# A change to a kernel

A Trainium2 kernel in raw Bass. Each change is traced through the code before it is run; then its result is given, and at the end why.

## The inputs

The reference program's inputs, by name, type and shape:

~~~text
x: float32 [64, 64, 256]
cond_8: float32 [64, 8]
L0_cond_W_base: float32 [256, 256]
L0_cond_b_base: float32 [256]
L0_cond_As: float32 [8, 16, 256]
L0_cond_Bs: float32 [8, 256, 16]
L0_ffn_gate_w: float32 [8, 256]
L0_ffn_w_gate: float32 [8, 256, 352]
L0_ffn_w_up: float32 [8, 256, 352]
L0_ffn_w_down: float32 [8, 352, 256]
L0_ffn_sw_gate: float32 [256, 704]
L0_ffn_sw_up: float32 [256, 704]
L0_ffn_sw_down: float32 [704, 256]
~~~

## The kernel

This version passes the check below. Parts that the changes do not touch are left out, as marked.

~~~python
from contextlib import ExitStack
import concourse.bass as bass
from concourse import mybir
F32 = mybir.dt.float32
F32R = mybir.dt.float32r
BF16 = mybir.dt.bfloat16
F16 = mybir.dt.float16
U16 = mybir.dt.uint16
I32 = mybir.dt.int32
ALU = mybir.AluOpType
ACT = mybir.ActivationFunctionType
AX = mybir.AxisListType
P = 128
TOPK = 2
LORA_SCALING = 2.0
ROUTED_SCALE = 2.5
def adaln_moe(nc, x, cond, w_base, b_base, lora_a, lora_b, gate_w, w_gate, w_up, w_down,
              sw_gate, sw_up, sw_down, out):
    NB, SEQ, D = x.shape
    E, RANK, _ = lora_a.shape
    F = w_gate.shape[2]
    FS = sw_gate.shape[1]
    T = NB * SEQ
    NT = T // P
    K = D // P
    ER = E * RANK
    DX = D + E
    FULL = F // P
    REST = F - FULL * P
    FC = FULL + 1
    NBLK = (TOPK * T + E * (P - 1)) // P
    NBLKP = NBLK + NBLK % 2
    GT = 512
    TG = GT // P
    HT = TG // 2
    NG = T // GT
    GB = GT // SEQ
    SFULL = FS // P
    HALF = FS - SFULL * P
    NC = SFULL + 1
    SW = 2 * FS
    NPG = 5
    NPRE = NPG * NC
    UE = NPRE
    UP = NPRE + NBLK
    TURN = 12
    WARM = 12
    RANK_AT, HOT_AT = 4, 9
    SOON = NT // 2
    N_HOT = 9
    def hot_tiles(u):
        first = [0]
        for w in range(HOT_AT, u + 1):
            first.append(min(first[-1] + (1, 3, 3, 3, 3, 1)[w % NC], NT))
        return range(first[-2], first[-1]) if u >= HOT_AT else range(0)
    LIST_AT = next(u for u in range(HOT_AT, NPRE) if NT - 1 in hot_tiles(u)) + 1
    assert K == 2 and ER == P and E == 8 and HALF == 64 and GT % SEQ == 0 and NG == 8 and NC == 6
    x_rows = x.rearrange("b s d -> (b s) d")
    out_rows = out.rearrange("b s d -> (b s) d")
    x1_dram = nc.dram_tensor("x1_halves", (T, 2 * D), U16, kind="Internal").ap()
    base_dram = nc.dram_tensor("base_rows", (NPG * GT, D), F32, kind="Internal").ap()
    y_dram = nc.dram_tensor("y_rows", (TOPK * T + NBLKP * P, D), F32, kind="Internal").ap()
    with ExitStack() as ctx:
        def sb(name, shape, dt=F32, where=ctx):
            return where.enter_context(nc.sbuf_tensor(name, shape, dt))
        def sem(name):
            return ctx.enter_context(nc.semaphore(name))
        bank = [ctx.enter_context(nc.psum_tensor(f"bank{i}", [P, 512], F32)) for i in range(8)]
# ... lines 69 to 75 left out
        sd_h = sb("sd_h", [P, NC, D], F32R)
# ... lines 77 to 80 left out
        sd_l = sb("sd_l", [P, NC, D], F32R)
# ... lines 82 to 90 left out
        gt_h = [sb(f"gt_h{i}", [P, GT], F32R) for i in range(2)]
# ... lines 92 to 116 left out
        GU, DN = K * 2 * F, FC * D
        REC = GU + DN
        HI, LO = 0, E * REC
        PAD = NT // 2
        R3 = [P, NT, E]
        def inside(what, at, shapes):
            with ExitStack() as own:
                sb(f"pad_{what}", [P, at], F32, own)
                return [sb(name, shape, dt, own) for name, shape, dt in shapes]
# ... lines 126 to 184 left out
        s_pool = sem("s_pool")
        s_raw, s_word, s_xsh, s_xsl = sem("s_raw"), sem("s_word"), sem("s_xsh"), sem("s_xsl")
        s_G, s_U, s_act, s_g, s_gh, s_gl = (sem(f"s_{n}") for n in ("G", "U", "act", "mul", "gh", "gl"))
        s_D, s_first, s_fin = sem("s_D"), sem("s_first"), sem("s_fin")
        s_res, s_base = sem("s_res"), sem("s_base")
        s_r, s_exp, s_exp_in = sem("s_r"), sem("s_exp"), sem("s_exp_in")
        s_mark, s_sums, s_rank = sem("s_mark"), sem("s_sums"), sem("s_rank")
        s_ids, s_hot, s_perm, s_routed, s_blk = sem("s_ids"), sem("s_hot"), sem("s_perm"), sem("s_routed"), sem("s_blk")
        s_row = [sem(f"s_row{i}") for i in range(3)]
        s_turn = [sem(f"s_turn{i}") for i in range(2)]
        s_rlo, s_rhi, s_rth, s_rtl, s_gT_e = sem("s_rlo"), sem("s_rhi"), sem("s_rth"), sem("s_rtl"), sem("s_gT_e")
        s_y = sem("s_y")
        s_sc = [sem(f"s_sc{i}") for i in range(4)]
        s_acc = [sem(f"s_acc{j}") for j in range(NG)]
        s_mix, s_emix, s_out = sem("s_mix"), sem("s_emix"), sem("s_out")
        block = ctx.enter_context(nc.Block())
        TX, MAIN, HB = bank[0:2], [bank[2], bank[3], bank[4], bank[6]], bank[5]
        G_B, U_B, Y_B = [bank[0], bank[2]], [bank[1], bank[3]], bank[4:6]
        RANK_B, PERM_B = bank[6], bank[7]
        IOTA_AT = (NT + 1) * E
        NB_AT = IOTA_AT + P + NBLKP
        assert NB_AT + E <= 512
        EG, EU, TB, YE = bank[0], bank[1], bank[2], bank[6:8]
        RT_B, TIE_AT = bank[7], NT * E
        RED_AT = TIE_AT + SOON * E
        MAX_AT = RED_AT + SOON
        assert MAX_AT + TG <= 512
        def known(i, below):
            return isinstance(i, int) and i < below
        def unit(j, c):
            return j * NC + c if j < NPG else UP + (j - NPG) * NC + c
        def n_up(u):
            if u < NPRE:
                return u + 1 - (u + 1) // NC
            if u < UP:
                return u + 1 - NPG
            return u + 1 - NPG - (u + 1 - UP) // NC
        def xs_of(j):
            return (j + NPG) % 2 if j < NPG else (1 if (j - NPG) % 2 == 0 else 2)
        def xs_before(j):
            return j - 1 if j == NPG else (j - 2 if j >= 2 and j != NPG + 1 else None)
        def three_pass(pe, o, lh, ll, rh, rl, start, stop, skip=False):
            pe.matmul(o, lh, rh, start=start, stop=False, skip_group_check=skip)
            pe.matmul(o, lh, rl, start=False, stop=False, skip_group_check=skip)
            return pe.matmul(o, ll, rh, start=False, stop=stop, skip_group_check=skip)
        def shared_part(i):
            if i < 2 * K:
                k, h = i // 2, i % 2
                return tuple(w[:, k, h * FS:(h + 1) * FS] for w in (sg_own, sg_h, sg_l))
            return tuple(w[:, (i - 4) * 3:(i - 4) * 3 + 3, :].rearrange("p c d -> p (c d)") for w in (sd_own, sd_h, sd_l))
        N_SPART = 6
        def routed_part(e, i):
            lo, rows_of = ((0, P), (2 * F, P), (GU, P), (GU + FULL * D, REST))[i]
            hi = (2 * F, 4 * F, GU + FULL * D, REC)[i]
            return (w_own[e][0:rows_of, lo:hi], w_all[0:rows_of, 0, e, lo:hi], w_all[0:rows_of, 1, e, lo:hi])
        N_PART = 4
        TURN_OF = [0, 1, 2, 3, 4, 5, 7, 6]
        @block.sync
        def _(sp):
            def load_x(i):
                if i >= 2:
                    sp.wait_ge(s_tx, 2 * (i - 1))
                sp.dma_start(xin[i % 2][:], x_rows[i * GT:(i + 1) * GT, :].rearrange("(t p) d -> p t d", p=P)
                             ).then_inc(s_xin[i % 2], 16)
            def load_shared_gu(k):
                for c, w in ((0, sw_gate), (SFULL * P, sw_up)):
                    sp.dma_start(sg_own[:, k, c:c + SFULL * P], w[k * P:(k + 1) * P, 0:SFULL * P]).then_inc(s_sraw[k], 16)
                for c, w in ((0, sw_gate), (HALF, sw_up)):
                    sp.dma_start(sg_own[:, k, 2 * SFULL * P + c:2 * SFULL * P + c + HALF],
                                 w[k * P:(k + 1) * P, SFULL * P:FS]).then_inc(s_sraw[k], 16)
            def load_shared_dn():
                sp.dma_start(sd_own[:, 0:SFULL, :], sw_down[0:SFULL * P, :].rearrange("(c p) d -> p c d", p=P)
                             ).then_inc(s_sraw[K], 16)
                for h in range(2):
                    sp.dma_start(sd_own[h * HALF:(h + 1) * HALF, SFULL, :], sw_down[SFULL * P:FS, :]).then_inc(s_sraw[K], 16)
            def load_expert(e):
                for w, c in ((w_gate, 0), (w_up, F)):
                    sp.dma_start(w_own[e][:, 0:GU].rearrange("p (k f) -> p k f", k=K)[:, :, c:c + F],
                                 w[e].rearrange("(k p) f -> p k f", p=P)).then_inc(s_wraw[e], 16)
                dn = w_own[e][:, GU:REC].rearrange("p (c d) -> p c d", c=FC)
                sp.dma_start(dn[:, 0:FULL, :], w_down[e][0:FULL * P, :].rearrange("(c p) d -> p c d", p=P)
                             ).then_inc(s_wraw[e], 16)
                sp.dma_start(dn[0:REST, FULL, :], w_down[e][FULL * P:F, :]).then_inc(s_wraw[e], 16)
            def store_x1(i):
                sp.wait_ge(s_half, 2 * (i + 1))
                sp.dma_start(x1_dram[i * GT:(i + 1) * GT, :].rearrange("(t p) d -> p t d", p=P), x1_half[i % 2][:]
                             ).then_inc(s_x1st[i % 2], 16)
            def load_raw(j, to):
                sp.wait_ge(s_x1st[j % 2], 16 * (j // 2 + 1))
                if 1 <= j <= NPG or j >= NPG + 2:
                    sp.wait_ge(s_xsh, 2 * j)
                sp.dma_start_transpose(to[:], x1_dram[j * GT:(j + 1) * GT, :]).then_inc(s_raw, 16)
            def turn_rows(i):
                sp.wait_ge(s_row[i % 3], 16 * (i // 3 + 1))
                if i >= 2:
                    sp.wait_ge(s_rlo, i - 1)
                    sp.wait_ge(s_rhi, i - 1)
                sp.dma_start_transpose(turned[i % 2][:], rows[i % 3][:]).then_inc(s_turn[i % 2], 16)
# ... lines 283 to 307 left out
            def load_res(j):
                if j >= 1:
                    sp.wait_ge(s_base, 16 * j)
                sp.dma_start(y_sb[:], x_rows[j * GT:(j + 1) * GT, :].rearrange("(t p) d -> p t d", p=P)).then_inc(s_res, 16)
            def store_base(j):
                sp.wait_ge(s_fin, 2 * (j + 1))
                sp.dma_start(base_dram[j * GT:(j + 1) * GT, :].rearrange("(t p) d -> p t d", p=P), y_sb[:]).then_inc(s_base, 16)
            load_expert(2)
# ... lines 316 to 338 left out
            def load_sums(j):
                start = base_dram if j < NPG else x_rows
                sp.dma_start(acc[j][:], start[j * GT:(j + 1) * GT, :].rearrange("(t p) d -> p t d", p=P)).then_inc(s_acc[j], 16)
                for c in range(TOPK):
                    r = c * T + j * GT
                    sp.dma_start(pick[c][j][:], y_dram[r:r + GT, :].rearrange("(t p) d -> p t d", p=P)).then_inc(s_acc[j], 16)
            def store_own(j):
                for h in range(2):
                    sp.wait_ge(s_fin, 2 * j + h + 1)
                    r = j * GT + h * 2 * P
                    sp.dma_start(out_rows[r:r + 2 * P, :].rearrange("(t p) d -> p t d", p=P), acc[j][:, 2 * h:2 * h + 2, :]
                                 ).then_inc(s_out, 16)
            def store_early(j):
                sp.wait_ge(s_emix, TOPK * TG * (j + 1))
                sp.dma_start(out_rows[j * GT:(j + 1) * GT, :].rearrange("(t p) d -> p t d", p=P), acc[j][:]).then_inc(s_out, 16)
            sp.wait_ge(s_D, UP)
            sp.wait_ge(s_base, 16 * NPG)
            load_raw(NPG + 1, raw_p)
            for i in range(4):
                sp.wait_ge(s_sc[i], 16 * ((NBLK - i + 3) // 4))
            load_sums(NPG)
            load_sums(0)
            load_sums(NPG + 1)
            load_sums(1)
            load_raw(NPG + 2, raw_p)
            load_sums(2)
            load_sums(NPG + 2)
            store_own(NPG)
            load_sums(3)
            store_early(0)
            load_sums(4)
            store_early(1)
            store_early(2)
            store_own(NPG + 1)
            store_early(3)
            store_early(4)
            last = NG - 1
            for n, (first, end) in enumerate(((0, 2), (2, 3), (3, 4))):
                sp.wait_ge(s_fin, 2 * last + n + 1)
                r = last * GT
                sp.dma_start(out_rows[r + first * P:r + end * P, :].rearrange("(t p) d -> p t d", p=P),
                             acc[last][:, first:end, :]).then_inc(s_out, 16)
            sp.wait_ge(s_out, 16 * (2 * (NG - NPG) + 1 + NPG))
        @block.gpsimd
        def _(pool):
            n_pool = [0]
            def link(ins):
                n_pool[0] += 1
                ins.then_inc(s_pool, 1)
                pool.wait_ge(s_pool, n_pool[0])
            pool.memset(spare[:], 0.0)
            link(pool.memset(ident[:], 1.0))
            pool.affine_select(out=ident[:], in_=ident[:], compare_op=ALU.is_equal, fill=0.0, base=0,
                               pattern=[[-1, P]], channel_multiplier=1).then_inc(s_ident, 1)
            small = dict(allow_small_or_imprecise_dtypes=True)
            pool.iota(down_e[:], pattern=[[-1, E]], base=E, channel_multiplier=0, **small)
            pool.iota(step128[:], pattern=[[P, NT]], base=0, channel_multiplier=0, **small)
# ... lines 396 to 409 left out
            def shared_low(i):
                own_ap, hi, lo = shared_part(i)
                pool.wait_ge(s_shi, i + 1)
                pool.tensor_tensor(lo, own_ap, hi.bitcast(F32), ALU.subtract).then_inc(s_slo, 1)
            def routed_low(e):
                for i in range(N_PART):
                    own_ap, hi, lo = routed_part(e, i)
                    pool.wait_ge(s_whi, TURN_OF[e] * N_PART + i + 1)
                    pool.tensor_tensor(lo, own_ap, hi.bitcast(F32), ALU.subtract).then_inc(s_wlo, 1)
            def split_low(j):
                b = xs_of(j)
                for k in range(K):
                    pool.wait_ge(s_xsh, 2 * j + k + 1)
                    pool.tensor_tensor(xs_l[b][:, k, :], xs_w[b][:, k, :], xs_h[b][:, k, :].bitcast(F32),
                                       ALU.subtract).then_inc(s_xsl, 1)
            def split_low_part(j, k, part):
                b, cols = xs_of(j), slice(part * P, (part + 1) * P)
                pool.wait_ge(s_xsh, 2 * j + k + 1)
                ins = pool.tensor_tensor(xs_l[b][:, k, cols], xs_w[b][:, k, cols], xs_h[b][:, k, cols].bitcast(F32),
                                         ALU.subtract)
                if part == 3:
                    ins.then_inc(s_xsl, 1)
# ... lines 432 to 459 left out
            def gather(i):
                if i >= 3:
                    pool.wait_ge(s_turn[(i - 3) % 2], 16 * ((i - 3) // 2 + 1))
                pool.indirect_dma_start(rows[i % 3][:], None, x1_dram,
                                        bass.IndirectOffsetOnAxis(ap=tok_i[:, i:i + 1], axis=0)
                                        ).then_inc(s_row[i % 3], 16)
            def scatter(i):
                pool.wait_ge(s_y, i + 1)
                pool.indirect_dma_start(y_dram, bass.IndirectOffsetOnAxis(ap=dst_i[:, i:i + 1], axis=0),
                                        y_sb[:, i % 4, :], None).then_inc(s_sc[i % 4], 16)
# ... lines 470 to 483 left out
        def _(pe):
            def turn_x(i):
                pe.wait_ge(s_xin[i % 2], 16 * (i // 2 + 1))
                if i >= 1:
                    pe.wait_ge(s_txl, 2 * i)
                for k in range(K):
                    for t in range(TG):
                        mm = pe.transpose(TX[k][:, t * P:(t + 1) * P], xin[i % 2][:, t, k * P:(k + 1) * P], ident[:])
                    mm.then_inc(s_tx, 1)
            def lora_in(i):
                h, lo = xt_h[i % 2], xt_l[i % 2]
                for k in range(K):
                    pe.wait_ge(s_txh, 2 * i + k + 1)
                    pe.matmul(HB[:, 0:GT], at_h[:, k, :], h[:, k, :], start=(k == 0), stop=False)
                    pe.matmul(HB[:, 0:GT], at_l[:, k, :], h[:, k, :], start=False, stop=False)
                for k in range(K):
                    pe.wait_ge(s_txl, 2 * i + k + 1)
                    mm = pe.matmul(HB[:, 0:GT], at_h[:, k, :], lo[:, k, :], start=False, stop=(k == K - 1))
                mm.then_inc(s_H, 1)
            def main(i, t):
                if i >= 1:
                    pe.wait_ge(s_x1, TG * (i - 1) + t + 1)
                for k in range(K):
                    three_pass(pe, MAIN[t][:, 0:DX], xt_h[i % 2][:, k, t * P:(t + 1) * P],
                               xt_l[i % 2][:, k, t * P:(t + 1) * P], wa_h[:, k, :], wa_l[:, k, :], k == 0, k == K - 1)
            def lora_out(i, t):
                if t == 0:
                    pe.wait_ge(s_hwl, i + 1)
                three_pass(pe, MAIN[t][:, 0:DX], hw_h[:, t * P:(t + 1) * P], hw_l[:, t * P:(t + 1) * P],
                           b_h[:], b_l[:], False, True, skip=True).then_inc(s_p, 1)
            pe.wait_ge(s_ident, 1)
            for _ in range(WARM):
                pe.transpose(bank[5][:, 0:P], ident[:], ident[:])
            pe.wait_ge(s_da, 16)
            for k in range(K):
                mm = pe.transpose(bank[7][:, k * P:(k + 1) * P], a_raw[:, k * P:(k + 1) * P], ident[:])
            mm.then_inc(s_aT, 1)
            pe.wait_ge(s_xfirst, 16)
            for t in range(TG):
                if t == HT:
                    pe.wait_ge(s_xin[0], 16)
                for k in range(K):
                    mm = pe.transpose(TX[k][:, t * P:(t + 1) * P], xin[0][:, t, k * P:(k + 1) * P], ident[:])
                    if t == TG - 1:
                        mm.then_inc(s_tx, 1)
            pe.wait_ge(s_dg, 16)
            for k in range(K):
# ... lines 531 to 541 left out
            for k in range(K):
                for o in range(K):
                    mm = pe.matmul(bank[2 + k][:, D:DX], base_raw[:, o, k * P:(k + 1) * P], gate_t[:, o * E:(o + 1) * E],
                                   start=(o == 0), stop=(o == K - 1))
                mm.then_inc(s_fold, 1)
            lora_in(0)
            pe.wait_ge(s_wal, K)
# ... lines 549 to 553 left out
            for o in range(K):
                mm = pe.matmul(bank[4][:, D:DX], b_raw[:, o, :], gate_t[:, o * E:(o + 1) * E], start=(o == 0), stop=(o == K - 1))
            mm.then_inc(s_fold, 1)
            for o in range(K):
                mm = pe.matmul(bank[6][:, 4 * E:5 * E], gate_t[:, K * E + o:K * E + o + 1].broadcast_to([P, P]),
                               gate_t[:, o * E:(o + 1) * E], start=(o == 0), stop=(o == K - 1))
            mm.then_inc(s_fold, 1)
            for i in range(NG):
                if i >= 1:
# ... lines 563 to 577 left out
                lora_out(i, 3)
            def into(to, j, col, ready):
                b, w = xs_of(j), slice(col * P, (col + 1) * P)
                for k in range(K):
                    mm = three_pass(pe, to[:, 0:GT], sg_h[:, k, w], sg_l[:, k, w], xs_h[b][:, k, :], xs_l[b][:, k, :],
                                    k == 0, k == K - 1)
                mm.then_inc(ready, 1)
            def gate(j, c):
                u = unit(j, c)
                if c == 0:
                    pe.wait_ge(s_xsl, K * (j + 1))
                if u == 0:
                    pe.wait_ge(s_slo, N_SPART)
                elif u == 1:
                    pe.wait_ge(s_x1, NT)
                elif u < NPRE or u > UP + 1:
                    if c == 1:
                        pe.wait_ge(s_gl, u - 1)
                    else:
                        pe.wait_ge(s_act, u - 1)
                into(G_B[c % 2], j, c if c < SFULL else 2 * SFULL, s_G)
            def up(j, c):
                u = unit(j, c)
                if c < SFULL:
                    if 2 <= u < NPRE or u > UP + 1:
                        pe.wait_ge(s_gl, u - 1)
                    into(U_B[c % 2], j, SFULL + c, s_U)
            def down(j, c):
                u, p = unit(j, c), c % 2
                pe.wait_ge(s_gl, u + 1)
                if c == 0 and j >= 1:
                    pe.wait_ge(s_fin, 2 * j)
                for t in range(TG):
                    to = Y_B[t // 2][:, (t % 2) * D:(t % 2 + 1) * D]
                    cols = slice(t * P, (t + 1) * P)
                    if c < SFULL:
                        mm = three_pass(pe, to, gt_h[p][:, cols], gt_l[p][:, cols], sd_h[:, c, :], sd_l[:, c, :],
                                        c == 0 and t % 2 == 0, False, skip=True)
                    else:
                        pe.matmul(to, gt_h[p][:, cols], sd_h[:, c, :], start=False, stop=False, skip_group_check=True)
                        mm = pe.matmul(to, gt_h[p][:, cols], sd_l[:, c, :], start=False, stop=True, skip_group_check=True)
                        if t == 1:
                            mm.then_inc(s_first, 1)
                mm.then_inc(s_D, 1)
            def rank():
                pe.wait_ge(s_const, 1)
                pe.wait_ge(s_sums, 1)
                W = (NT + 1) * E
                sums = upto_tile[(NT.bit_length() - 2) % 2]
                pe.matmul(RANK_B[:, 0:W], tri[:], mark[:, PAD:, :].rearrange("p t e -> p (t e)"),
                          start=True, stop=False)
                pe.matmul(RANK_B[:, 0:W], ones[:], sums[:, PAD - 1:, :].rearrange("p t e -> p (t e)"),
                          start=False, stop=True).then_inc(s_rank, 1)
            def permute(t):
                pe.wait_ge(s_hot, t + 1)
                for c in range(TOPK):
                    mm = pe.matmul(PERM_B[:, c * NBLKP:(c + 1) * NBLKP], row_hot[t % N_HOT][:, c, :], blk_hot[t % N_HOT][:, c, :],
                                   start=(t == 0 and c == 0), stop=(t == NT - 1), skip_group_check=True)
                mm.then_inc(s_perm, 1)
            order = [(j, c) for j in range(NG) for c in range(NC)]
            for u, (j, c) in enumerate(order[:NPRE]):
                gate(j, c)
                if u == RANK_AT + 1:
                    rank()
                if u >= 2:
                    down(*order[u - 2])
                for t in hot_tiles(u - 2):
                    permute(t)
                up(j, c)
            down(*order[NPRE - 2])
            pe.wait_ge(s_wlo, N_PART * E)
            pe.wait_ge(s_blk, 1)
            def expert_of(b):
                _, es = nc.values_load_multi_w_load_instructions(
                    blk_e[0:1, bass.ds(b, 1)], engines=[mybir.EngineType.PE], min_val=0, max_val=E - 1,
                    skip_runtime_bounds_check_because="VectorE clips them to E - 1", bass_reorder=False)
                return es[0]
            def e_turn_g(i):
                pe.wait_ge(s_g, i + (UE + 1))
                for c in range(FC):
                    n = P if c < FULL else REST
                    mm = pe.transpose(TB[0:n, c * P:(c + 1) * P], g[:, c * P:c * P + n], ident[:])
                mm.then_inc(s_gT_e, 1)
            def e_gate_up(i, par, e, following):
                pe.wait_ge(s_rtl, i + 1)
                e_next = e
                for to, c, ready in ((EG, 0, s_G), (EU, F, s_U)):
                    for k in range(K):
                        wh, wl = (w_all[:, h, bass.ds(e, 1), k * 2 * F + c:k * 2 * F + c + F]
                                  .rearrange("p e f -> p (e f)") for h in range(2))
                        mm = three_pass(pe, to[:, 0:F], rt_h[par][:, k * P:(k + 1) * P], rt_l[par][:, k * P:(k + 1) * P],
                                        wh, wl, k == 0, k == K - 1)
                    mm.then_inc(ready, 1)
                    if c == 0 and following is not None:
                        e_next = expert_of(following)
                return e_next
            def e_down(i, par, e):
                pe.wait_ge(s_gl, i + (UE + 1))
                if not known(i, 2):
                    pe.wait_ge(s_y, i - 1)
                for c in range(FC):
                    n = P if c < FULL else REST
                    cols = slice(c * P, (c + 1) * P)
                    both = w_all[0:n, :, bass.ds(e, 1), GU + c * D:GU + (c + 1) * D].rearrange("p h e d -> p h (e d)")
                    high = w_all[0:n, 0, bass.ds(e, 1), GU + c * D:GU + (c + 1) * D].rearrange("p e d -> p (e d)")
                    pe.matmul(YE[par][:, 0:2 * D].rearrange("p (h d) -> p h d", h=2), gt_h[par][0:n, cols], both,
                              start=(c == 0), stop=False, skip_group_check=True)
                    mm = pe.matmul(YE[par][:, 0:D], gt_l[par][0:n, cols], high, start=False, stop=(c == FC - 1),
                                   skip_group_check=True)
                mm.then_inc(s_D, 1)
            def e_step(i, par, e_prev, e, following):
                e_turn_g(i - 1)
                e_next = e_gate_up(i, par, e, following)
                e_down(i - 1, 1 - par, e_prev)
                return e_next
            kept = [pe.alloc_register(f"expert{n}") for n in range(2)]
            def keep(*es):
                for r, e in zip(kept, es):
                    pe.reg_mov(r, pe.to_reg(e))
            def as_kept():
                return [pe.snap(r, min_val=0, max_val=E - 1) for r in kept]
            before = expert_of(0)
            expert = e_gate_up(0, 0, before, 1)
            down(*order[NPRE - 1])
            keep(expert, e_step(1, 1, before, expert, 2))
            n_turns = (NBLK - 3) // TURN
            with pe.Fori(0, n_turns) as q:
                before, expert = as_kept()
                for s in range(TURN):
                    before, expert = expert, e_step(q * TURN + (2 + s), s % 2, before, expert, q * TURN + (3 + s))
                keep(before, expert)
            i = n_turns * TURN + 2
            before, expert = as_kept()
            for n in range(i, NBLK):
                before, expert = expert, e_step(n, n % 2, before, expert, None if n + 1 == NBLK else n + 1)
            e_turn_g(NBLK - 1)
            for v, (j, c) in enumerate(order[NPRE:]):
                gate(j, c)
                if v >= 2:
                    down(*order[NPRE + v - 2])
                if v == 0:
                    e_down(NBLK - 1, (NBLK - 1) % 2, before)
                up(j, c)
            for last in order[-2:]:
                down(*last)
        @block.scalar
        def _(sc):
            sc.dma_start(a_raw[:], lora_a.rearrange("e r c -> (e r) c")).then_inc(s_da, 16)
            sc.dma_start(cond_in[:], cond).then_inc(s_dcond, 16)
            sc.dma_start(g_raw[:], gate_w).then_inc(s_dg, 16)
            sc.dma_start(b_row[:], b_base.rearrange("(k p) -> k p", p=P)).then_inc(s_dc, 16)
            sc.wait_ge(s_ident, 1)
            sc.activation(spare[0:1, 2:3], ident[0:1, 0:1], ACT.Exp)
            sc.wait_ge(s_aT, 1)
            sc.copy(at_h[:].rearrange("p k r -> p (k r)"), bank[7][:, 0:K * P]).then_inc(s_ath, 1)
            def x_high(i):
                for k in range(K):
                    sc.wait_ge(s_tx, 2 * i + k + 1)
                    sc.copy(xt_h[i % 2][:, k, :], TX[k][:, 0:GT]).then_inc(s_txh, 1)
            def hw_high(i):
                sc.wait_ge(s_hw, i + 1)
                if i >= 1:
                    sc.wait_ge(s_p, TG * i)
                sc.copy(hw_h[:], HB[:, 0:GT]).then_inc(s_hwh, 1)
            def shared_high(i):
                sc.wait_ge(s_sraw[i // 2], 16 * (4, 4, 3)[i // 2])
                own_ap, hi, _ = shared_part(i)
                sc.copy(hi, own_ap).then_inc(s_shi, 1)
            def routed_high(e, i):
                if i == 0:
                    sc.wait_ge(s_wraw[e], 16 * 4)
                own_ap, hi, _ = routed_part(e, i)
                sc.copy(hi, own_ap).then_inc(s_whi, 1)
            def halves(i, h):
                sc.wait_ge(s_x1, TG * (i + 1))
                if i >= 2:
                    sc.wait_ge(s_x1st[i % 2], 16 * (i // 2))
                words = x1[i % 2][:].bitcast(U16).rearrange("p t (d h) -> p t d h", h=2)
                sc.copy(x1_half[i % 2][:, :, h * D:(h + 1) * D], words[:, :, 0:D, h]).then_inc(s_half, 1)
            def word(j, k, h):
                b, before = xs_of(j), xs_before(j)
                sc.wait_ge(s_raw, 16 * (j + 1))
                if before is not None:
                    sc.wait_ge(s_G, unit(before, NC - 1) + 1)
                words = xs_w[b][:, k, :].bitcast(U16).rearrange("p (t h) -> p t h", h=2)
                sc.copy(words[:, :, h], (raw if j <= NPG else raw_p)[:, 2 * h + k, :]).then_inc(s_word, 1)
            def split_high(j, k):
                b = xs_of(j)
                sc.wait_ge(s_word, 4 * j + 2 * k + 2)
                sc.copy(xs_h[b][:, k, :], xs_w[b][:, k, :]).then_inc(s_xsh, 1)
            def split(j, k):
                word(j, k, 0)
                word(j, k, 1)
                split_high(j, k)
            x_high(0)
            sc.wait_ge(s_gT, 1)
            sc.copy(gate_t[:], bank[6][:, 0:K * (E + 1)]).then_inc(s_gate, 1)
            sc.wait_ge(s_cT, 1)
            sc.copy(w_er[:], bank[7][:, K * P:K * P + NB]).then_inc(s_wer, 1)
            for k in range(K):
                sc.wait_ge(s_fold, k + 1)
                sc.copy(wa_h[:, k, :], bank[2 + k][:, 0:DX]).then_inc(s_wah, 1)
            def second_factor():
                sc.wait_ge(s_fold, K + 1)
                sc.copy(b_h[:], bank[4][:, 0:DX]).then_inc(s_bh, 1)
                sc.wait_ge(s_fold, K + 2)
                sc.copy(bias[:, D:DX], bank[6][:, 4 * E:5 * E]).then_inc(s_bg, 1)
            def router_exp(i):
                sc.wait_ge(s_exp_in, i + 1)
                rows_of = slice(i * TG, (i + 1) * TG)
                sc.activation(prob[:, rows_of, :], pos[:, rows_of, :], ACT.Exp).then_inc(s_exp, 1)
# ... lines 789 to 806 left out
                    split(0, i - 5)
            router_exp(NG - 1)
            sc.activation(spare[0:1, 2:3], ident[0:1, 0:1], ACT.Silu)
            def silu(j, c):
                u = unit(j, c)
                sc.wait_ge(s_G, u + 1)
                if u >= 1:
                    sc.wait_ge(s_g, u)
                if c < SFULL:
                    sc.activation(act[:], G_B[c % 2][:, 0:GT], ACT.Silu).then_inc(s_act, 1)
                else:
                    sc.activation(act[HALF:P, :], G_B[c % 2][0:HALF, 0:GT], ACT.Silu).then_inc(s_act, 1)
            def g_high(j, c):
                u, n = unit(j, c), P if c < SFULL else HALF
                sc.wait_ge(s_g, u + 1)
                if u >= 2:
                    sc.wait_ge(s_D, u if u == UP else u - 1)
                sc.copy(gt_h[c % 2][0:n, :], (U_B if c < SFULL else G_B)[c % 2][0:n, 0:GT]).then_inc(s_gh, 1)
            def r_word_high(i):
                sc.wait_ge(s_turn[i % 2], 16 * (i // 2 + 1))
                if i >= 2:
                    sc.wait_ge(s_U, n_up(UE + i - 2))
                words = rt_w[i % 2][:].bitcast(U16).rearrange("p (k s h) -> p k s h", k=K, h=2)
                sc.copy(words[:, :, :, 1], turned[i % 2][:, K:2 * K, :]).then_inc(s_rhi, 1)
            def r_high(i):
                sc.wait_ge(s_rlo, i + 1)
                sc.wait_ge(s_rhi, i + 1)
                sc.copy(rt_h[i % 2][:], rt_w[i % 2][:]).then_inc(s_rth, 1)
            def e_high(i):
                sc.wait_ge(s_gT_e, i + 1)
                sc.copy(gt_h[i % 2][:, 0:FC * P], TB[:, 0:FC * P]).then_inc(s_gh, 1)
            def e_silu(i):
                sc.wait_ge(s_G, UE + i + 1)
                sc.wait_ge(s_g, UE + i)
                sc.activation(act[:, 0:F], EG[:, 0:F], ACT.Silu).then_inc(s_act, 1)
            silu(0, 0)
            halves(NG - 1, 0)
            g_high(0, 0)
# ... lines 845 to 861 left out
                    r_high(0)
            r_word_high(1)
            e_silu(0)
            r_high(1)
            for i in range(1, NBLK):
                if i + 1 < NBLK:
                    r_word_high(i + 1)
                e_high(i - 1)
                if i + 1 < NBLK:
                    r_high(i + 1)
                if 8 <= i < 14:
                    k, n = divmod(i - 8, 3)
                    if n < 2:
                        word(NPG, k, n)
                    else:
                        split_high(NPG, k)
                e_silu(i)
            e_high(NBLK - 1)
            for u in range(UP, UP + (NG - NPG) * NC):
                j, c = NPG + (u - UP) // NC, (u - UP) % NC
                silu(j, c)
                g_high(j, c)
                if c in (1, 2) and j + 1 < NG:
                    split(j + 1, c - 1)
        @block.vector
        def _(v):
            v.wait_ge(s_dcond, 16)
            v.tensor_scalar(cond_er[:].rearrange("b (e r) -> b e r", e=E),
                            cond_in[:].rearrange("b (e r) -> b e r", r=1).broadcast_to([NB, E, RANK]),
                            LORA_SCALING, None, ALU.mult).then_inc(s_cond, 1)
            v.wait_ge(s_ath, 1)
            v.tensor_tensor(at_l[:].rearrange("p k r -> p (k r)"), bank[7][:, 0:K * P],
                            at_h[:].rearrange("p k r -> p (k r)").bitcast(F32), ALU.subtract).then_inc(s_atl, 1)
            def x_low(i, k):
                v.wait_ge(s_txh, 2 * i + k + 1)
                v.tensor_tensor(xt_l[i % 2][:, k, :], TX[k][:, 0:GT], xt_h[i % 2][:, k, :].bitcast(F32),
                                ALU.subtract).then_inc(s_txl, 1)
            def lora_weigh(i):
                v.wait_ge(s_H, i + 1)
                if i == 0:
                    v.wait_ge(s_wer, 1)
                w = w_er[:, i * GB:(i + 1) * GB].rearrange("p (b o) -> p b o", o=1).broadcast_to([P, GB, SEQ])
                v.tensor_tensor(HB[:, 0:GT].rearrange("p (b o) -> p b o", b=GB),
                                HB[:, 0:GT].rearrange("p (b o) -> p b o", b=GB), w, ALU.mult).then_inc(s_hw, 1)
            def hw_low(i):
                v.wait_ge(s_hwh, i + 1)
                v.tensor_tensor(hw_l[:], HB[:, 0:GT], hw_h[:].bitcast(F32), ALU.subtract).then_inc(s_hwl, 1)
            def add_bias(i, t):
                v.wait_ge(s_p, TG * i + t + 1)
                if i == 0 and t == 0:
                    v.wait_ge(s_dbias, 16)
                    v.wait_ge(s_bg, 1)
                if i >= 2 and t == 0:
                    v.wait_ge(s_half, 2 * (i - 1))
                    v.wait_ge(s_exp_in, i - 1)
                v.tensor_tensor(x1[i % 2][:, t, :], MAIN[t][:, 0:DX], bias[:], ALU.add).then_inc(s_x1, 1)
            x_low(0, 0)
            x_low(0, 1)
            for k in range(K):
                v.wait_ge(s_wah, k + 1)
                v.tensor_tensor(wa_l[:, k, :], bank[2 + k][:, 0:DX], wa_h[:, k, :].bitcast(F32),
                                ALU.subtract).then_inc(s_wal, 1)
            count = [0]
            def link(ins, cost=2):
                count[0] += 1
                ins.then_inc(s_r, 1)
                v.wait_ge(s_r, count[0])
                return cost
            def small(ins):
                return link(ins, cost=1)
            def logits_less_max(i):
                of, rows_of = x1[i % 2][:, :, D:DX], slice(i * TG, (i + 1) * TG)
                v.wait_ge(s_x1, TG * (i + 1))
                most = RT_B[:, MAX_AT:MAX_AT + TG]
                link(v.tensor_reduce(most, of, AX.X, ALU.max))
                v.tensor_tensor(pos[:, rows_of, :], of, most.rearrange("p (t o) -> p t o", o=1)
                                .broadcast_to([P, TG, E]), ALU.subtract).then_inc(s_exp_in, 1)
            chance = RT_B[:, 0:NT * E].rearrange("p (t e) -> p t e", e=E)
            def routing(first, end):
                n = end - first
                def part(a):
                    return a[:, first:end, :]
                def over_e(a):
                    return a[:, first:end].rearrange("p (t o) -> p t o", o=1).broadcast_to([P, n, E])
                def flat(a):
                    return part(a).rearrange("p t e -> p (t e)")
                v.wait_ge(s_const, 1)
                v.wait_ge(s_exp, end // TG)
                total, p = RT_B[:, RED_AT:RED_AT + n], part(chance)
                tie = RT_B[:, TIE_AT:TIE_AT + n * E].rearrange("p (t e) -> p t e", e=E)
# ... lines 952 to 955 left out
                for c in range(TOPK):
# ... lines 957 to 965 left out
                    else:
                        yield small(v.tensor_tensor(tie, tie, over_e(red), ALU.is_equal))
                v.tensor_tensor(mark[:, PAD + first:PAD + end, :], part(hot[0]), tie, ALU.add).then_inc(s_mark, 1)
                yield small(v.tensor_copy(part(hot[1]), tie))
            def some(todo, cost):
                while cost > 0:
                    cost -= next(todo, cost)
            soon = routing(0, SOON)
            for i in range(NG):
                lora_weigh(i)
                hw_low(i)
                if i == 0:
                    v.wait_ge(s_bh, 1)
                    v.tensor_tensor(b_l[:], bank[4][:, 0:DX], b_h[:].bitcast(F32), ALU.subtract).then_inc(s_bl, 1)
                if i >= 1:
                    logits_less_max(i - 1)
# ... lines 982 to 1070 left out
            def mul(j, c):
                u = unit(j, c)
                v.wait_ge(s_act, u + 1)
                if c < SFULL:
                    v.wait_ge(s_U, n_up(u))
                    v.tensor_tensor(U_B[c % 2][:, 0:GT], U_B[c % 2][:, 0:GT], act[:], ALU.mult).then_inc(s_g, 1)
                else:
                    v.tensor_tensor(G_B[c % 2][0:HALF, 0:GT], G_B[c % 2][HALF:P, 0:GT], act[HALF:P, :], ALU.mult
                                    ).then_inc(s_g, 1)
            def g_low(j, c):
                u, p = unit(j, c), c % 2
                v.wait_ge(s_gh, u + 1)
                if c < SFULL:
                    v.tensor_tensor(gt_l[p][:], U_B[p][:, 0:GT], gt_h[p][:].bitcast(F32), ALU.subtract).then_inc(s_gl, 1)
                else:
                    v.tensor_tensor(gt_h[p][HALF:P, :], G_B[p][0:HALF, 0:GT], gt_h[p][0:HALF, :].bitcast(F32),
                                    ALU.subtract).then_inc(s_gl, 1)
            def final(j, to):
                for h in range(2):
                    if h == 0:
                        v.wait_ge(s_first, j + 1)
                    else:
                        v.wait_ge(s_D, unit(j, NC - 1) + 1)
                    if j == NG - 1 and h == 1:
                        for t in range(2):
                            v.tensor_tensor(to[:, 2 + t, :], Y_B[1][:, t * D:(t + 1) * D], to[:, 2 + t, :], ALU.add
                                            ).then_inc(s_fin, 1)
                    else:
                        rows_of = to[:, 2 * h:2 * h + 2, :].rearrange("p t d -> p (t d)")
                        v.tensor_tensor(rows_of, Y_B[h][:, 0:2 * D], rows_of, ALU.add).then_inc(s_fin, 1)
            def base(j):
                v.wait_ge(s_res, 16 * (j + 1))
                final(j, y_sb)
            def r_word_low(i):
                v.wait_ge(s_turn[i % 2], 16 * (i // 2 + 1))
                if i >= 2:
                    v.wait_ge(s_U, n_up(UE + i - 2))
                words = rt_w[i % 2][:].bitcast(U16).rearrange("p (k s h) -> p k s h", k=K, h=2)
                v.tensor_copy(words[:, :, :, 0], turned[i % 2][:, 0:K, :]).then_inc(s_rlo, 1)
            def r_low(i):
                v.wait_ge(s_rth, i + 1)
                v.tensor_tensor(rt_l[i % 2][:], rt_w[i % 2][:], rt_h[i % 2][:].bitcast(F32), ALU.subtract
                                ).then_inc(s_rtl, 1)
            todo, place = routing(SOON, NT), places()
            steps_at = {0: (0, 6), 1: (2, 5), 2: (2, 1000), 4: (0, 6), 5: (3, 6), 6: (0, 6), 7: (3, 7), 8: (3, 1000)}
            for u in range(NPRE):
                j, c = divmod(u, NC)
                mul(j, c)
                tiles = list(hot_tiles(u))
                early, late = steps_at.get(u, (0, 0))
                if tiles and 0 < c < SFULL:
                    hots(tiles.pop(0))
# ... lines 1123 to 1134 left out
            def e_mul(i):
                v.wait_ge(s_act, UE + i + 1)
                v.wait_ge(s_U, n_up(UE + i))
                if i >= 1:
                    v.wait_ge(s_gT_e, i)
                v.tensor_tensor(g[:, 0:F], EU[:, 0:F], act[:, 0:F], ALU.mult).then_inc(s_g, 1)
            def e_low(i):
                v.wait_ge(s_gh, UE + i + 1)
                v.tensor_tensor(gt_l[i % 2][:, 0:FC * P], TB[:, 0:FC * P], gt_h[i % 2][:, 0:FC * P].bitcast(F32),
                                ALU.subtract).then_inc(s_gl, 1)
            def e_y(i):
                v.wait_ge(s_D, UE + i + 1)
                if i < 4:
                    v.wait_ge(s_base, 16 * NPG)
                else:
                    v.wait_ge(s_sc[i % 4], 16 * (i // 4))
                v.tensor_reduce(y_sb[:, i % 4, :], YE[i % 2][:, 0:2 * D].rearrange("p (h d) -> p d h", h=2), AX.X, ALU.add).then_inc(s_y, 1)
# ... lines 1152 to 1166 left out
            e_y(NBLK - 1)
            def mix(j, to, picks, counted, before, some_of):
                for n in some_of:
                    c, t = divmod(n, TG)
                    if c == 1:
                        v.wait_ge(counted, before + t + 1)
                    v.scalar_tensor_tensor(out=to[:, t, :], in0=picks[c][:, t, :], scalar=top_w[c][:, j * TG + t:j * TG + t + 1],
                                           in1=to[:, t, :], op0=ALU.mult, op1=ALU.add).then_inc(counted, 1)
            def sums(j, first, end):
                v.wait_ge(s_acc[j], 16 * (1 + TOPK))
                counted, before = (s_emix, TOPK * TG * j) if j < NPG else (s_mix, TOPK * TG * (j - NPG))
                mix(j, acc[j], [pick[c][j] for c in range(TOPK)], counted, before, range(first, end))
            one_at = {(5, 3): (5, 4), (5, 4): (0, 2), (5, 5): (0, 3), (6, 1): (1, 3), (6, 2): (6, 0), (6, 3): (6, 5),
                      (6, 4): (2, 3), (6, 5): (2, 4), (7, 1): (3, 5), (7, 2): (7, 4), (7, 3): (4, 3)}
            sums_at = {(5, 2): [(5, 0, 4)], (5, 3): [(5, 5, 8), (0, 0, 2)], (5, 5): [(0, 4, 8)],
                       (6, 0): [(1, 0, 3)], (6, 1): [(1, 4, 8)], (6, 2): [(6, 1, 5)], (6, 3): [(6, 6, 8), (2, 0, 3)],
                       (6, 5): [(2, 5, 8), (3, 0, 2)], (7, 0): [(3, 2, 5)], (7, 1): [(3, 6, 8), (7, 0, 4)],
                       (7, 2): [(7, 5, 8), (4, 0, 3)], (7, 3): [(4, 4, 8)]}
            for n in range((NG - NPG) * NC):
                j, c = NPG + n // NC, n % NC
                mul(j, c)
                if (j, c) in one_at:
                    of, first = one_at[(j, c)]
                    sums(of, first, first + 1)
                g_low(j, c)
                if c == 0 and j > NPG:
                    v.wait_ge(s_mix, TOPK * TG * (j - NPG))
                    final(j - 1, acc[j - 1])
                for some_of in sums_at.get((j, c), []):
                    sums(*some_of)
            v.wait_ge(s_mix, TOPK * TG * (NG - NPG))
            final(NG - 1, acc[NG - 1])
_INS = ['x', 'cond_8', 'L0_cond_W_base', 'L0_cond_b_base', 'L0_cond_As', 'L0_cond_Bs', 'L0_ffn_gate_w',
        'L0_ffn_w_gate', 'L0_ffn_w_up', 'L0_ffn_w_down', 'L0_ffn_sw_gate', 'L0_ffn_sw_up', 'L0_ffn_sw_down']
def kernel(**inputs):
    import numpy as _np
    import concourse.bacc as _bacc
    from concourse import mybir as _mybir
    from concourse.bass_utils import run_bass_kernel_spmd as _run
    nc = _bacc.Bacc("TRN2", target_bir_lowering=False, num_devices=1)
    arrays, args = {}, []
    for name in _INS:
        a = _np.ascontiguousarray(inputs[name])
        arrays[f"in_{name}_dram"] = a
        args.append(nc.dram_tensor(f"in_{name}_dram", a.shape, _mybir.dt.from_np(a.dtype), kind="ExternalInput").ap())
    args.append(nc.dram_tensor("out_0_dram", inputs['x'].shape, _mybir.dt.float32, kind="ExternalOutput").ap())
    adaln_moe(nc, *args)
    r = _run(nc, [arrays], core_ids=[0])
    return r.results[0]["out_0_dram"]
~~~

## The check

Each version is built for the chip and then run in the instruction-level simulator with its race detector on. The run must end, and the outputs must be finite and agree with the reference within bounds. A version can fail by a data race, a semaphore race, a deadlock, NaN or inf, wrong values, a read of memory that it has not written, or a refusal by the build. The simulator fills memory that was never written with NaN and refuses most reads of bytes that still belong to an earlier tile. The race detector takes semaphore waits and drains, with what follows from them, as order. Queue order serves between TensorE's matmuls and transposes, except in the row-tile case below; on another engine it does not order a compute instruction's write after an earlier compute instruction's read, whatever the distance. It also counts as data races, when nothing orders them, two engines on one PSUM bank and 32-partition quadrant, reads included; two matmuls from different row tiles of one tiling mode into one bank and quadrant; and two Pool instructions in which different Q7 cores both read or both write the same 16 partitions, the cores being counted from each operand's start partition. A wait on an engine's compute instruction covers its earlier compute instructions. Most reads of SBUF or PSUM bytes last written under another tensor's name are refused, padding included.

## Change 1, to the kernel above

~~~diff
--- before.py
+++ after.py
@@ -32,6 +32,7 @@
     NBLKP = NBLK + NBLK % 2
     GT = 512
     TG = GT // P
+    HC = GT // 2
     HT = TG // 2
     NG = T // GT
     GB = GT // SEQ
@@ -373,7 +374,7 @@
             store_early(3)
             store_early(4)
             last = NG - 1
-            for n, (first, end) in enumerate(((0, 2), (2, 3), (3, 4))):
+            for n, (first, end) in ((0, (0, 2)), (2, (3, 4))):
                 sp.wait_ge(s_fin, 2 * last + n + 1)
                 r = last * GT
                 sp.dma_start(out_rows[r + first * P:r + end * P, :].rearrange("(t p) d -> p t d", p=P),
@@ -634,6 +635,17 @@
                     mm = pe.matmul(PERM_B[:, c * NBLKP:(c + 1) * NBLKP], row_hot[t % N_HOT][:, c, :], blk_hot[t % N_HOT][:, c, :],
                                    start=(t == 0 and c == 0), stop=(t == NT - 1), skip_group_check=True)
                 mm.then_inc(s_perm, 1)
+            def down_last():
+                j, c = NG - 1, NC - 1
+                u, p = unit(j, c), c % 2
+                for h in range(2):
+                    pe.wait_ge(s_gl, u + 1 + h)
+                    for t in range(2 * h, 2 * h + 2):
+                        to = Y_B[h][:, (t % 2) * D:(t % 2 + 1) * D]
+                        cols = slice(t * P, (t + 1) * P)
+                        pe.matmul(to, gt_h[p][:, cols], sd_h[:, c, :], start=False, stop=False, skip_group_check=True)
+                        mm = pe.matmul(to, gt_h[p][:, cols], sd_l[:, c, :], start=False, stop=True, skip_group_check=True)
+                    mm.then_inc((s_first, s_D)[h], 1)
             order = [(j, c) for j in range(NG) for c in range(NC)]
             for u, (j, c) in enumerate(order[:NPRE]):
                 gate(j, c)
@@ -718,8 +730,8 @@
                 if v == 0:
                     e_down(NBLK - 1, (NBLK - 1) % 2, before)
                 up(j, c)
-            for last in order[-2:]:
-                down(*last)
+            down(*order[-2])
+            down_last()
         @block.scalar
         def _(sc):
             sc.dma_start(a_raw[:], lora_a.rearrange("e r c -> (e r) c")).then_inc(s_da, 16)
@@ -822,6 +834,16 @@
                 if u >= 2:
                     sc.wait_ge(s_D, u if u == UP else u - 1)
                 sc.copy(gt_h[c % 2][0:n, :], (U_B if c < SFULL else G_B)[c % 2][0:n, 0:GT]).then_inc(s_gh, 1)
+            def silu_last(h):
+                u, p, cols = unit(NG - 1, NC - 1), (NC - 1) % 2, slice(h * HC, (h + 1) * HC)
+                sc.wait_ge(s_G, u + 1)
+                sc.wait_ge(s_g, u)
+                sc.activation(act[HALF:P, cols], G_B[p][0:HALF, cols], ACT.Silu).then_inc(s_act, 1)
+            def g_high_last(h):
+                u, p, cols = unit(NG - 1, NC - 1), (NC - 1) % 2, slice(h * HC, (h + 1) * HC)
+                sc.wait_ge(s_g, u + 1 + h)
+                sc.wait_ge(s_D, u - 1)
+                sc.copy(gt_h[p][0:HALF, cols], G_B[p][0:HALF, cols]).then_inc(s_gh, 1)
             def r_word_high(i):
                 sc.wait_ge(s_turn[i % 2], 16 * (i // 2 + 1))
                 if i >= 2:
@@ -877,12 +899,19 @@
                         split_high(NPG, k)
                 e_silu(i)
             e_high(NBLK - 1)
-            for u in range(UP, UP + (NG - NPG) * NC):
+            for u in range(UP, UP + (NG - NPG) * NC - 1):
                 j, c = NPG + (u - UP) // NC, (u - UP) % NC
                 silu(j, c)
                 g_high(j, c)
                 if c in (1, 2) and j + 1 < NG:
                     split(j + 1, c - 1)
+            for h in range(2):
+                silu_last(h)
+            for h in range(2):
+                g_high_last(h)
+            sc.wait_ge(s_fin, 2 * (NG - 1) + 2)
+            r = (NG - 1) * GT + 2 * P
+            sc.dma_start(out_rows[r:r + P, :].rearrange("(t p) d -> p t d", p=P), acc[NG - 1][:, 2:3, :]).then_inc(s_out, 16)
         @block.vector
         def _(v):
             v.wait_ge(s_dcond, 16)
@@ -1101,6 +1130,15 @@
             def base(j):
                 v.wait_ge(s_res, 16 * (j + 1))
                 final(j, y_sb)
+            def mul_last(h):
+                u, p, cols = unit(NG - 1, NC - 1), (NC - 1) % 2, slice(h * HC, (h + 1) * HC)
+                v.wait_ge(s_act, u + 1 + h)
+                v.tensor_tensor(G_B[p][0:HALF, cols], G_B[p][HALF:P, cols], act[HALF:P, cols], ALU.mult).then_inc(s_g, 1)
+            def g_low_last(h):
+                u, p, cols = unit(NG - 1, NC - 1), (NC - 1) % 2, slice(h * HC, (h + 1) * HC)
+                v.wait_ge(s_gh, u + 1 + h)
+                v.tensor_tensor(gt_h[p][HALF:P, cols], G_B[p][0:HALF, cols], gt_h[p][0:HALF, cols].bitcast(F32),
+                                ALU.subtract).then_inc(s_gl, 1)
             def r_word_low(i):
                 v.wait_ge(s_turn[i % 2], 16 * (i // 2 + 1))
                 if i >= 2:
@@ -1182,7 +1220,7 @@
                        (6, 0): [(1, 0, 3)], (6, 1): [(1, 4, 8)], (6, 2): [(6, 1, 5)], (6, 3): [(6, 6, 8), (2, 0, 3)],
                        (6, 5): [(2, 5, 8), (3, 0, 2)], (7, 0): [(3, 2, 5)], (7, 1): [(3, 6, 8), (7, 0, 4)],
                        (7, 2): [(7, 5, 8), (4, 0, 3)], (7, 3): [(4, 4, 8)]}
-            for n in range((NG - NPG) * NC):
+            for n in range((NG - NPG) * NC - 1):
                 j, c = NPG + n // NC, n % NC
                 mul(j, c)
                 if (j, c) in one_at:
@@ -1194,6 +1232,10 @@
                     final(j - 1, acc[j - 1])
                 for some_of in sums_at.get((j, c), []):
                     sums(*some_of)
+            for h in range(2):
+                mul_last(h)
+            for h in range(2):
+                g_low_last(h)
             v.wait_ge(s_mix, TOPK * TG * (NG - NPG))
             final(NG - 1, acc[NG - 1])
 _INS = ['x', 'cond_8', 'L0_cond_W_base', 'L0_cond_b_base', 'L0_cond_As', 'L0_cond_Bs', 'L0_ffn_gate_w',
~~~

### Trace

1. The diff, hunk by hunk.
- `HC = GT // 2` = 256 columns.
- SP tail: two stores of `acc[7]` (tiles 0:2 and 3:4) instead of three; waits on `s_fin`, increments `s_out`.
- `down_last`: the down matmuls of unit (7, 5) in two halves; reads `gt_h[1]` and `sd_h`/`sd_l` chunk 5, writes `Y_B[h]` (banks 4, 5); `s_gl`, `s_first`, `s_D`.
- PE tail: `down(*order[-2])`, then `down_last()`.
- `silu_last`, `g_high_last`: ScalarE reads `G_B[1]` = `bank[2]` partitions 0:64 by column half; `s_G`, `s_g`, `s_act`, `s_D`, `s_gh`.
- ScalarE tail: loop shortened by one unit, two silus, two copies, and a DMA of `acc[7][:, 2:3, :]`.
- `mul_last`, `g_low_last`: VectorE reads and writes `bank[2]` by column half; `s_act`, `s_g`, `s_gh`, `s_gl`.
- VectorE tail: loop shortened by one unit, then two muls and two lows.

2. Numbers. `NC` = 6, `SFULL` = 5, `HALF` = 64, `NG` = 8, `NPG` = 5. Let u = `unit(7, 5)` = `UP` + 2·6 + 5 = `UP` + 17, and p = 5 % 2 = 1. `G_B = [bank[0], bank[2]]`, so `G_B[1]` is `bank[2]`. Half 0 is columns 0:256 and half 1 is columns 256:512, both in the same 2 KiB bank. The printed waits (`u + 1` per unit) put `s_act`, `s_g`, `s_gh` and `s_gl` at u once unit u−1 is done. The removed loop trip (7, 5) held `silu`, `g_high`, `mul` and `g_low`. `one_at` and `sums_at` have no (7, 5) entry, and `split` runs only for c in (1, 2), so nothing else goes with it.

3. The new chain, by value.
- ScalarE: `silu_last(0)` waits `s_G` ≥ u+1 and `s_g` ≥ u, then `s_act` → u+1.
- `silu_last(1)` has the same two waits, `sc.wait_ge(s_G, u + 1)` and `sc.wait_ge(s_g, u)`, with no `h` in them; `s_act` → u+2.
- `g_high_last(0)` waits `s_g` ≥ u+1; `g_high_last(1)` waits `s_g` ≥ u+2; `s_gh` → u+1, u+2.
- VectorE: `mul_last(0)` waits `s_act` ≥ u+1, `s_g` → u+1; `mul_last(1)` waits `s_act` ≥ u+2, `s_g` → u+2.
- `g_low_last(0)` waits `s_gh` ≥ u+1; `g_low_last(1)` waits `s_gh` ≥ u+2; `s_gl` → u+1, u+2.
- PE: `down_last` waits `s_gl` ≥ u+1, then u+2.

Is there a cycle? The longest chain is silu0, silu1, mul1, g_high1, g_low1, PE half 1, and every wait names an increment issued earlier along such a chain. Each value is reached, so no deadlock arises here.

4. Does anything order `silu_last(1)` against `mul_last(0)`? `silu_last(1)` reads `G_B[p][0:HALF, cols]`, which is bank 2, partitions 0–63 (quadrants 0 and 1), columns 256:512. `mul_last(0)` writes `G_B[p][0:HALF, cols]`, the same bank and quadrants, columns 0:256. `mul_last(0)` waits only for `s_act` ≥ u+1, which silu0 raises on completion; that says nothing of silu1. `silu_last(1)` waits `s_g` ≥ u, which `mul(7, 4)` met and which silu0 had already waited for; u+1 would be needed to follow `mul_last(0)`. The instruction before `mul_last(0)` on VectorE is `g_low(7, 4)`, waiting `s_gh` ≥ u, raised by `g_high(7, 4)`, which precedes both silus. No wait runs in either direction. The Trainium skill, "PSUM — Partial Sum Buffer", states that a different address in the same bank and quadrant still collides, ScalarE against VectorE included, and the check counts two engines on one bank and quadrant as a data race. The bytes are disjoint, yet the pair is an unordered bank conflict on every schedule.

5. The next pairs in bank 2.
- `g_high_last(0)` reads partitions 0:64, columns 0:256, after `s_g` ≥ u+1. `mul_last(1)` writes partitions 0:64, columns 256:512, after `s_act` ≥ u+2. Both are released once silu1 and mul0 finish, and neither waits for the other: a second conflict.
- `g_low_last(0)` reads partitions 0:64 after `s_gh` ≥ u+1. `g_high_last(1)` reads partitions 0:64 after `s_g` ≥ u+2. Two readers on two engines with no wait between them, and the check includes reads: a third conflict.
- In the version before the change the chain silu → mul → g_high → g_low covered the whole bank at each link, through `s_act`, `s_g` and `s_gh`. The split removes that exclusivity.

6. SBUF side of the halves. `act[HALF:P, cols]` is written by silu h and read by mul h under `s_act` ≥ u+1+h; the earlier reader `mul(7, 4)` is covered by `s_g` ≥ u. `gt_h[1]` was last read by the down of unit u−2 (c = 3), and `sc.wait_ge(s_D, u - 1)` covers that. `g_low_last(h)` writes `gt_h[1][64:128, cols]` behind `s_gh`, which inherits that `s_D` wait. PE half h reads tiles 2h and 2h+1, columns 256h to 256h+256, exactly the half that `s_gl` ≥ u+1+h announces for both partition ranges. These accesses are ordered by the quoted waits.

7. `down_last` and `final(7, acc[7])`. `Y_B[h]` for t = 2h, 2h+1 equals `Y_B[t // 2]`. All flags are `start=False`, continuing the group opened at c = 0. `s_first` gets its eighth increment after half 0, meeting `v.wait_ge(s_first, j + 1)` = 8. `s_D` reaches u+1 after half 1, meeting `unit(j, NC - 1) + 1`. VectorE reads bank 4 while PE writes bank 5, which are different banks. Every PE write to bank 4 precedes the `s_first` increment in queue order, which serves on TensorE. Counts and values hold.

8. The stores. `final(7)` raises `s_fin` to 15 (tiles 0:2), 16 (tile 2) and 17 (tile 3). SP waits 14+0+1 = 15 for tiles 0:2 and 14+2+1 = 17 for tile 3. ScalarE waits 2·7+2 = 16 for tile 2, rows r = 3584+256 = 3840 to 3968, which SP no longer writes. The final wait is 16·(2·3+1+5) = 16·12. The stores are `store_own` 2+2, `store_early` 5, SP tail 2 and ScalarE 1, twelve in all. Only the full count 192 is waited for, so it needs every increment from both queues. A plain DMA from the ScalarE queue is HWDGE and legal, as the Trainium skill, "DMA: Bandwidth & Descriptors", states. The output side is complete and ordered.

9. Build. No new tensor or semaphore is allocated. `mul_last` keeps one SBUF input and one PSUM input, and `g_low_last` likewise; dtypes match the full-width forms and the column slices are contiguous and aligned. The left-out lines do not decide any of the steps above.

10. Weighing. Counts, stores and values are sound, and no hang is in view. The faults are three bank conflicts on `bank[2]`, quadrants 0 and 1, each lacking any ordering wait on every schedule. The first met should be `silu_last(1)` on ScalarE against `mul_last(0)` on VectorE, followed by the two pairs of step 5. The race detector is expected to stop the run with a PSUM bank conflict, a data race.

Verdict before the run: it fails with a data race (chance of passing: 3 in 100).

### Result

The version failed with a data race.

~~~text
PsumBankConflict: PSUM bank conflict (core 0): DVE WRITE(bank2) and the earlier Activation READ(bank2) both use PSUM bank 2, partitions 0-31, and nothing orders them: the earlier instruction is Activation instruction #527 and engine DVE is only synchronized with Activation instructions through #526.
Prior Instruction I-6741 : ACT Activation wait:S[s_mul]>=118 out=[dt.float32@act_set+33024:[[512, 64], [1, 256]]] in=[dt.float32@bank2_set+256:[[512, 64], [1, 256]], 0, 1, 0] func=ActivationFunctionType.Silu  update:S[s_act]++1
Current Instruction I-8579 : DVE TensorTensor wait:S[s_act]>=119 out=[dt.float32@bank2_set:[[512, 64], [1, 256]]] in=[dt.float32@bank2_set+32768:[[512, 64], [1, 256]], dt.float32@act_set+32768:[[512, 64], [1, 256]]] op=AluOpType.mult  update:S[s_mul]++1
~~~

## Trying a fix

Step 4 found it: with u = 118, `s_act` >= 119 covers `silu_last(0)` (Activation #526), not `silu_last(1)` (#527). Step 5's pairs need the same cure: each phase must wait for both halves of the previous one, because both halves share `bank2`.

~~~diff
--- before.py
+++ after.py
@@ -842,5 +842,5 @@
             def g_high_last(h):
                 u, p, cols = unit(NG - 1, NC - 1), (NC - 1) % 2, slice(h * HC, (h + 1) * HC)
-                sc.wait_ge(s_g, u + 1 + h)
+                sc.wait_ge(s_g, u + 2)
                 sc.wait_ge(s_D, u - 1)
                 sc.copy(gt_h[p][0:HALF, cols], G_B[p][0:HALF, cols]).then_inc(s_gh, 1)
@@ -1133,9 +1133,9 @@
             def mul_last(h):
                 u, p, cols = unit(NG - 1, NC - 1), (NC - 1) % 2, slice(h * HC, (h + 1) * HC)
-                v.wait_ge(s_act, u + 1 + h)
+                v.wait_ge(s_act, u + 2)
                 v.tensor_tensor(G_B[p][0:HALF, cols], G_B[p][HALF:P, cols], act[HALF:P, cols], ALU.mult).then_inc(s_g, 1)
             def g_low_last(h):
                 u, p, cols = unit(NG - 1, NC - 1), (NC - 1) % 2, slice(h * HC, (h + 1) * HC)
-                v.wait_ge(s_gh, u + 1 + h)
+                v.wait_ge(s_gh, u + 2)
                 v.tensor_tensor(gt_h[p][HALF:P, cols], G_B[p][0:HALF, cols], gt_h[p][0:HALF, cols].bitcast(F32),
                                 ALU.subtract).then_inc(s_gl, 1)
~~~

Both silus now precede both muls, both muls precede both copies, and both copies precede both subtractions, so ScalarE and VectorE never hold `bank[2]` together. `down_last` still starts on half 0 after the first `s_gl` increment, and the split stores stay. Each u + 2 is reached by two increments that wait on nothing later, so no cycle arises. The remaining risk is a hidden fault in the tail, whose counts and values held in steps 7 and 8. Chance of passing: 93 in 100.

The patched version passed the check.

The run confirms the three waits together in the simulator; no wait was run alone, and the patched version was not run on a chip. The patch cures the fault. It gives up the overlap of ScalarE and VectorE across halves, but `down_last` may still start half 0 before `g_low_last(1)`. "must wait for both halves" is too strong: finishing half 0's chain before `silu_last(1)`, or separate banks, would also serve.

## Why change 1 failed

The deciding rule, stated by the check and by the Trainium skill, "PSUM — Partial Sum Buffer", is that two engines must be ordered per bank and quadrant, not per address. In the original kernel `silu` read the full width in one instruction, so the `s_act` wait in `mul` covered the whole of that read.

The result on a chip would be harmed when the two overlap: that page reports a collision error and mostly wrong data for the reader, for disjoint columns too, while a write that collides only with a read landed intact (not run on a chip).

The trace in hindsight. Step 4 decided it, naming the reported pair and the missing wait. Step 2 inferred the semaphore levels from printed waits, since some increments lie in left-out lines; the message's thresholds agree with u (`UP` = 101, plus 17), and the patched version, which rests on the same levels, ran to the end. The second and third conflicts of step 5 were not reported, because the detector stopped at the first; the patched version orders both pairs. `down_last` and the stores of steps 7 and 8 stand unchanged in the patched version, which settles those counts (`s_fin` 15, 16, 17; twelve stores, 192) for the simulator.

To carry over. When a ScalarE and VectorE chain through a PSUM bank is split into column halves so that the engines overlap, check each half on one engine against the other half on the other engine. Accesses by two engines to one bank and quadrant, reads included, must be ordered by waits even where their columns are disjoint, or be moved to separate banks or quadrants.
